# Four stacked graph-attention layers over eight batches of 1024 nodes

A Trainium2 kernel in raw Bass, and a series of changes to it. Each change is traced through the code, then its result is given.

set_up loads x_sb, turns both adjacency matrices into additive masks and builds the identities; two score_layer calls and two gat_layer calls then update x_sb in place, and finish stores it. Each layer is software pipelined: every engine runs the same `pre`, `body` and `last` parts over a list of steps, and on PE each step runs the preparation of later maps before values for u and scores for a later u. PE fills the wk, s2 and acc banks of PSUM, ACT and DVE evacuate them, ACT takes exponentials, DVE and GpSimd normalise and combine, and SP refills the value slots v_sl (and in score_layer the stacks st_q and st_k) by DMA. Slots alternate by map number, and inside a layer all order between engines, and within one engine where a buffer is reused, comes from semaphore counts such as v_in, p_done, av_done and acc_free.

## The inputs

The reference program's inputs, by name, type and shape:

~~~text
x: float32 [8, 1024, 128]
adj: int32 [1024, 1024]
L0_gnn_Ws: float32 [128, 64]
L0_gnn_Wt: float32 [128, 64]
L0_gnn_Wc: float32 [128, 128]
L1_gnn_Wq: float32 [128, 128]
L1_gnn_Wk: float32 [128, 128]
L1_gnn_Wv: float32 [128, 128]
L1_gnn_Wo: float32 [128, 128]
L1_gnn_bo: float32 [128]
L2_gnn_W: float32 [128, 128]
L2_gnn_a: float32 [256, 1]
L2_gnn_node_weights: float32 [1024]
L2_gnn_node_bias: float32 [1024]
L2_gnn_ln_gamma: float32 [128]
L2_gnn_ln_beta: float32 [128]
L3_gnn_W: float32 [128, 128]
L3_gnn_a: float32 [256, 1]
~~~

## The kernel

This version passes the check below. Parts that the changes do not touch are left out, as marked.

~~~python
from contextlib import ExitStack
import numpy as np
import concourse.bass as bass
from concourse import mybir
from concourse.alu_op_type import AluOpType as ALU
ACT = mybir.ActivationFunctionType
F32, F16, BF16, I32 = mybir.dt.float32, mybir.dt.float16, mybir.dt.bfloat16, mybir.dt.int32
P = 128
B = 8
N = 1024
D = 128
T = N // P
HALF = 512
BIG = 1.0e30
EPS = 1e-5
SPLIT = 64.0
VSCALE = 256.0
SHIFT = 1024.0
PBIAS = float(12 * np.log(2.0))
ALPHA = 0.2
def build(nc, x, adj, adj_t, w_st, w_c, w_q, w_k, w_v, w_o, b_o, w_2, a_2, nw, nb, gamma, beta, w_3, w_3t, a_3, out):
    with ExitStack() as ctx:
        x_sb = ctx.enter_context(nc.sbuf_tensor("x_sb", [P, B * T, D], F32))
        mask_a = ctx.enter_context(nc.sbuf_tensor("mask_a", [P, T, N], BF16))
        mask_t = ctx.enter_context(nc.sbuf_tensor("mask_t", [P, T, N], BF16))
        ident_f = ctx.enter_context(nc.sbuf_tensor("ident_f", [P, P], F32))
        ident_b = ctx.enter_context(nc.sbuf_tensor("ident_b", [P, P], BF16))
        ident_h = ctx.enter_context(nc.sbuf_tensor("ident_h", [P, P], F16))
        shared = dict(x_sb=x_sb, mask_a=mask_a, mask_t=mask_t, ident_f=ident_f, ident_b=ident_b, ident_h=ident_h)
        set_up(nc, x, adj, adj_t, **shared)
        score_layer(nc, Score("L0", heads=1, maps=2, work_banks=1, rot=2, pool=(3,)),
                    dict(qk=[w_st], v=w_c), **shared)
        score_layer(nc, Score("L1", heads=4, maps=4, work_banks=2, rot=4, pool=(1, 4, 7)),
                    dict(qk=[w_q, w_k], v=w_v, o=w_o, b=b_o), **shared)
        gat_layer(nc, Gat("L2", gated=True), dict(v=w_2, s=a_2, gate=nw, shift=nb, gamma=gamma, beta=beta), **shared)
        gat_layer(nc, Gat("L3", gated=False), dict(v=w_3, vt=w_3t, s=a_3), **shared)
        finish(nc, x_sb, out)
def set_up(nc, x, adj, adj_t, x_sb, mask_a, mask_t, ident_f, ident_b, ident_h):
    RING = 4
    with ExitStack() as ctx:
        ring = ctx.enter_context(nc.sbuf_tensor("adj_ring", [P, RING, N], I32))
        x_in = ctx.enter_context(nc.semaphore("x_in"))
        adj_in = [ctx.enter_context(nc.semaphore(f"adj_in{r}")) for r in range(RING)]
        masked = ctx.enter_context(nc.semaphore("masked"))
        blank = ctx.enter_context(nc.semaphore("blank"))
        block = ctx.enter_context(nc.Block())
        @block.sync
        def _(sp):
            for k in range(2 * T):
                if k >= RING:
                    sp.wait_ge(masked, k - RING + 1)
                src = (adj, adj_t)[k // T]
                nc.sync.dma_start(ring[:, k % RING], src[(k % T) * P:(k % T + 1) * P, :]).then_inc(adj_in[k % RING], 16)
        @block.scalar
        def _(act):
            for b in range(B):
                nc.scalar.dma_start(x_sb[:, b * T:(b + 1) * T], x[b].rearrange("(t p) d -> p t d", p=P)).then_inc(x_in, 16)
            act.wait_ge(x_in, 16 * B)
        @block.vector
        def _(dve):
            for k in range(2 * T):
                dve.wait_ge(adj_in[k % RING], 16 * (k // RING + 1))
                nc.vector.tensor_scalar((mask_a, mask_t)[k // T][:, k % T], ring[:, k % RING], 0.0, -BIG,
                                        ALU.is_le, ALU.mult).then_inc(masked, 1)
        @block.gpsimd
        def _(pool):
            for ident in (ident_f, ident_b, ident_h):
                nc.gpsimd.memset(ident[:], 0.0).then_inc(blank, 1)
            for k, ident in enumerate((ident_f, ident_b, ident_h)):
                pool.wait_ge(blank, k + 1)
                nc.gpsimd.affine_select(out=ident[:], in_=ident[:], compare_op=ALU.not_equal, fill=1.0,
                                        base=0, pattern=[[-1, P]], channel_multiplier=1)
class Score:
    def __init__(self, name, heads, maps, work_banks, rot, pool):
        self.name, self.heads, self.maps, self.work_banks, self.rot, self.pool = name, heads, maps, work_banks, rot, pool
        self.batches = maps // heads
# ... lines 77 to 88 left out
    def norm_at(self, part, s, later=0):
# ... lines 90 to 92 left out
        return m if t == 0 and m >= 0 and (part != "last" or m < self.maps) else None
    def work(self, part, s):
        prologue = [("T", 0), ("T", 1)] + [("QK", k) for k in range(self.projections)] + [("V", 0), ("V", 1)]
        got = []
# ... lines 97 to 123 left out
def rsqrt_steps(pool, nc, mean_var, rvar, guess, rstd, root_s, done, var_ready, tick):
    NEWTON = 4
    WAITS = 3 + 4 * NEWTON - 1
# ... lines 127 to 148 left out
def score_layer(nc, sc, w, x_sb, mask_a, mask_t, ident_f, ident_b, ident_h):
    NS, S, L, dh, multi = sc.maps, sc.steps, sc.name, sc.dh, sc.multi
    PLACES = 4
    EXP_SCALE = 1.0 / SPLIT ** 2 / (float(np.sqrt(dh)) if multi else 1.0)
    KH = sc.projections + 2
    N_QK = len(w["qk"])
    N_ST = 1 if multi else 2
    S1_ROWS = [96] if multi else [128, 64]
    S2_ROWS = [97] if multi else [128, 65]
    USES = {part: sc.uses(part) for part in ("pre", "body", "last")}
    N_PRE, N_BODY = len(USES["pre"]), len(USES["body"])
    assert N_BODY % sc.work_banks == 0
    with ExitStack() as ctx:
        def sb(name, shape, dt):
            return ctx.enter_context(nc.sbuf_tensor(f"{L}_{name}", shape, dt))
        def ps(name, shape, dt=F32):
            return ctx.enter_context(nc.psum_tensor(f"{L}_{name}", shape, dt))
        def sem(name):
            return ctx.enter_context(nc.semaphore(f"{L}_{name}"))
        def sem_multi(name):
            return sem(name) if multi else None
        w_qk = [sb(f"w_qk{k}", [P, P], F32) for k in range(N_QK)]
        w_v = sb("w_v", [P, D], F32)
        stats = sb("stats", [P, T, 6], F32)
        mean_var = sb("mean_var", [P, T, 2], F32)
        rvar = sb("rvar", [P, T], F32)
        guess = sb("guess", [P, T], I32)
        rstd = sb("rstd", [P, T], F32)
        hn = sb("hn", [P, T, D], F32)
        h_t = sb("h_t", [P, N], F32)
        stage_hi = [sb(f"stage_hi{k}", [P, N], F16) for k in range(N_QK)]
        stage_lo = [sb(f"stage_lo{k}", [P, N], F16) for k in range(N_QK)]
        stage_v = sb("stage_v", [P, sc.heads, T, sc.vw], F16)
# ... lines 182 to 214 left out
        stat_s = sem("stat_s")
        var_ready = sem("var_ready")
        root_s = sem("root_s")
        rstd_ready = sem("rstd_ready")
        ln_ready = sem("ln_ready")
        wk_full = sem("wk_full")
        hi_done = sem("hi_done")
        h_ready = sem("h_ready")
        qk_ready = sem("qk_ready")
        v_ready = sem("v_ready")
        s1_done = sem("s1_done")
        m_row = sem("m_row")
        ot_ready = sem_multi("ot_ready")
        x_done = sem_multi("x_done")
        st_in = [sem(f"st_in{m}") for m in range(NS)]
        v_in = [sem(f"v_in{m}") for m in range(NS)]
        mx_s = sem("mx_s")
        m_col = sem("m_col")
        s2_full = sem("s2_full")
        p32_done = sem("p32_done")
        phi_done = sem("phi_done")
        plo_dve = sem("plo_dve")
        plo_pool = sem("plo_pool")
        av_done = sem("av_done")
        acc_lo = sem_multi("acc_lo")
        ep_s = sem("ep_s")
        acc_free = sem("acc_free")
        o_ready = sem_multi("o_ready")
        xb_ready = sem_multi("xb_ready")
        def map_no(i, m):
            return i * NS + m
        def batch_no(i, m):
            return i * sc.batches + m // sc.heads
        def wait_released(eng, i, kind, m, k):
            if kind == "T":
                eng.wait_ge(h_ready, 2 * (i * sc.batches + m) + k + 1)
            elif kind == "QK":
                eng.wait_ge(qk_ready, sc.projections * (i * sc.batches + m) + k + 1)
            elif kind == "V":
                eng.wait_ge(v_ready, 2 * (i * sc.batches + m) + k + 1)
            elif kind == "S1":
                eng.wait_ge(s1_done, 2 * T * map_no(i, m) + k + 1)
            elif kind == "M":
                eng.wait_ge(m_row, 2 * map_no(i, m) + k + 1)
            elif kind == "OT":
                eng.wait_ge(ot_ready, 2 * i + k + 1)
            elif kind == "WO":
                eng.wait_ge(x_done, 2 * i + k + 1)
        def use_no(part, i, n):
            return n if part == "pre" else N_PRE + i * N_BODY + n
        def bank_of(part, n):
            return (n if part == "pre" else N_PRE + n) % sc.work_banks
        def pooled(t):
            return sum(a <= t for a in sc.pool)
        def wait_low(eng, i, u):
            m, t = divmod(u, T)
            if t in sc.pool:
                eng.wait_ge(plo_pool, map_no(i, m) * pooled(T - 1) + pooled(t))
            else:
                eng.wait_ge(plo_dve, map_no(i, m) * (T - pooled(T - 1)) + t + 1 - pooled(t))
        def parts(eng, body):
            body("pre", 0, sc.pre)
            with eng.Fori(0, sc.iters - 1) as i:
                body("body", i, range(S))
            body("last", sc.iters - 1, range(S))
        def has(part, u):
            return u >= 0 and (part != "last" or u < S)
        block = ctx.enter_context(nc.Block())
        @block.sync
        def _(sp):
            for dst, src in [*zip(w_qk, w["qk"]), (w_v, w["v"])] + ([(w_o, w["o"]), (b_o, w["b"])] if multi else []):
                sp.dma_start(dst[:], src).then_inc(w_in, 16)
            sp.wait_ge(ready, 1)
            def fill_stack(i, m):
                slot, h = m % NS, m % sc.heads
                sp.wait_ge(qk_ready, sc.projections * batch_no(i, m) + sc.projections)
                if multi:
                    rows = slice(h * dh, (h + 1) * dh)
                    moves = [(st_q[slot][0], stage_hi[0], rows, 0), (st_q[slot][0], stage_hi[0], rows, dh),
                             (st_q[slot][0], stage_lo[0], rows, 2 * dh), (st_k[slot][0], stage_hi[1], rows, 0),
                             (st_k[slot][0], stage_lo[1], rows, dh), (st_k[slot][0], stage_hi[1], rows, 2 * dh)]
                else:
                    q, k = slice(0, 64), slice(64, 128)
                    moves = [(st_q[slot][0], stage_hi[0], q, 0), (st_q[slot][0], stage_lo[0], q, 64),
                             (st_k[slot][0], stage_hi[0], k, 0), (st_k[slot][0], stage_hi[0], k, 64),
                             (st_q[slot][1], stage_hi[0], q, 0), (st_k[slot][1], stage_lo[0], k, 0)]
                for dst, src, rows, at in moves:
                    sp.dma_start(dst[at:at + rows.stop - rows.start, :], src[rows, :]).then_inc(st_in[slot], 16)
            def fill_values(i, m):
                sp.wait_ge(v_ready, 2 * batch_no(i, m) + 2)
                sp.dma_start(v_sl[m % NS][:], stage_v[:, m % sc.heads]).then_inc(v_in[m % NS], 16)
            def body(part, i, steps):
                for s in steps:
                    if multi and part == "pre" and s == steps[0]:
                        for m in range(NS):
                            fill_stack(i, m)
                            fill_values(i, m)
                    elif multi and part == "body" and s in (13, 14, 21, 28):
                        m = (13, 14, 21, 28).index(s)
                        sp.wait_ge(av_done, (map_no(i, m) + 1) * T)
                        fill_stack(i, NS + m)
                        fill_values(i, NS + m)
                    elif not multi:
                        m, t = divmod(s + sc.rot + 10, T)
                        if t == 0 and m >= 0 and (part != "last" or m < NS):
                            if m >= NS:
                                sp.wait_ge(s2_full, map_no(i, m - 1) * T)
                            fill_stack(i, m)
                        m, t = divmod(s + sc.rot + 8, T)
                        if t == 0 and m >= 0 and (part != "last" or m < NS):
                            if m >= NS:
                                sp.wait_ge(av_done, map_no(i, m - 1) * T)
                            fill_values(i, m)
            parts(sp, body)
        @block.tensor
        def _(pe):
            pe.wait_ge(ready, 2)
            def take_bank(part, i, n):
# ... lines 333 to 335 left out
                elif part != "pre":
                    wait_released(pe, 0, *USES["pre"][N_PRE + back])
                    wait_released(pe, i - 1, *USES["body"][N_BODY + back])
                return wk[:, bank_of(part, n)]
            def work(part, i, n, kind, m, k):
                bank = take_bank(part, i, n)
                if kind == "T":
# ... lines 343 to 367 left out
                elif kind == "OT":
                    pe.wait_ge(o_ready, map_no(i, NS))
                    for t in range(4):
                        last = pe.transpose(bank[:, t * P:(t + 1) * P], o[:, 4 * k + t], ident_f[:])
                elif kind == "WO":
                    pe.wait_ge(ot_ready, 2 * i + k + 1)
                    for t in range(4):
                        last = pe.matmul(bank[:, t * P:(t + 1) * P], o_t[:, (4 * k + t) * P:(4 * k + t + 1) * P], w_o[:],
                                         start=(t == 0), stop=(t == 3), skip_group_check=True)
                last.then_inc(wk_full, 1)
            def values(part, i, u):
                m, t = divmod(u, T)
                slot = m % NS
                if t == 0:
                    pe.wait_ge(v_in[slot], (i + m // NS + 1) * 16)
                    pe.wait_ge(acc_free, map_no(i, m) + 1)
                pe.wait_ge(phi_done, i * S + u + 1)
                wait_low(pe, i, u)
                v = v_sl[slot]
                for n in range(T):
# ... lines 388 to 395 left out
                    last = pe.matmul(acc_tile(n, 0, dh + 1), lo, v[:, t, 0:dh + 1], start=False, stop=(t == T - 1),
                                     skip_group_check=True)
                last.then_inc(av_done, 1)
            def scores(part, i, u):
                m, t = divmod(u, T)
                slot = m % NS
# ... lines 402 to 412 left out
            def body(part, i, steps):
                n = 0
                for s in steps:
                    for kind, m, k in sc.work(part, s):
                        work(part, i, n, kind, m, k)
                        n += 1
                    if has(part, s + sc.rot):
                        values(part, i, s + sc.rot)
                    if has(part, s + sc.rot + 2):
                        scores(part, i, s + sc.rot + 2)
# ... lines 423 to 426 left out
            def work(part, i, n, kind, m, k):
                bank = wk[:, bank_of(part, n)]
                act.wait_ge(wk_full, use_no(part, i, n) + 1)
                b = i * sc.batches + m
                if kind == "T":
                    act.activation(h_t[:, k * HALF:(k + 1) * HALF], bank, ACT.Relu).then_inc(h_ready, 1)
                elif kind == "OT":
                    act.activation(o_t[:, k * HALF:(k + 1) * HALF], bank, ACT.Copy).then_inc(ot_ready, 1)
                elif kind == "QK":
                    if k == 0 and not (part == "pre" and m == 0):
                        for slot in (range(NS) if multi else [(m - 1) % NS]):
                            act.wait_ge(st_in[slot], (i + 1 if multi else i + (m - 1) // NS + 1) * 6 * 16)
                    act.activation(stage_hi[k // 2][:, k % 2 * HALF:(k % 2 + 1) * HALF], bank, ACT.Copy)\
                       .then_inc(hi_done, 1)
                elif kind == "V":
                    if k == 0 and not (part == "pre" and m == 0):
                        for slot in (range(NS) if multi else [(m - 1) % NS]):
                            act.wait_ge(v_in[slot], (i + 1 if multi else i + (m - 1) // NS + 1) * 16)
                    act.activation(stage_v[:, :, 4 * k:4 * k + 4, 0:dh].rearrange("p h t d -> p t h d"),
                                   bank.rearrange("p (t h d) -> p t h d", t=4, h=sc.heads), ACT.Copy)\
                       .then_inc(hi_done, 1)
# ... lines 448 to 461 left out
            def body(part, i, steps):
                n = 0
                for s in steps:
                    for kind, m, k in sc.work(part, s):
                        if kind in ("T", "QK", "V", "OT"):
                            work(part, i, n, kind, m, k)
                        n += 1
                    u = s + sc.rot
                    if multi and has(part, u) and u % T == T - 1:
                        low_columns(i, u // T)
                    if has(part, u + 2):
                        probabilities(part, i, u + 2)
            parts(act, body)
        @block.vector
        def _(dve):
# ... lines 477 to 495 left out
            def norm_rows(i, m):
# ... lines 497 to 499 left out
                for t in range(T):
                    dve.tensor_scalar(hn[:, t], x_sb[:, b * T + t], mean_var[:, t, 0:1], rstd[:, t:t + 1],
                                      ALU.subtract, ALU.mult).then_inc(ln_ready, 1)
            def work(part, i, n, kind, m, k):
                bank = wk[:, bank_of(part, n)]
                half = slice(k % 2 * HALF, (k % 2 + 1) * HALF)
# ... lines 506 to 516 left out
                elif kind == "S1":
# ... lines 518 to 522 left out
                    if k == 2 * T - 1:
                        dve.wait_ge(s1_done, 2 * T * (map_no(i, m) + 1))
                        dve.tensor_tensor(mx[:, g], mx_half[:, g, 0], mx_half[:, g, 1], ALU.max).then_inc(mx_s, 1)
                        dve.wait_ge(mx_s, map_no(i, m) + 1)
                        dve.tensor_scalar(mneg[:, g], mx[:, g], -1.0 / SHIFT, None, ALU.mult).then_inc(m_col, 1)
                elif kind == "M":
                    dve.wait_ge(wk_full, use_no(part, i, n) + 1)
                    dve.tensor_copy(st_q[m % NS][-1][sc.mrow:sc.mrow + 1, half], bank[sc.mrow:sc.mrow + 1, :])\
                       .then_inc(m_row, 1)
                elif kind == "WO":
                    dve.wait_ge(wk_full, use_no(part, i, n) + 1)
                    dve.wait_ge(xb_ready, i + 1)
                    xs = x_sb[:, bass.ds(i * T + 4 * k, 4)]
                    dve.tensor_tensor(xs, xs, bank.rearrange("p (t d) -> p t d", t=4), ALU.add).then_inc(x_done, 1)
            def low_parts(i, u):
                dve.wait_ge(phi_done, i * S + u + 1)
                dve.tensor_tensor(p_lo[:, u % PLACES], p32[:, u % PLACES], p_hi[:, u % PLACES], ALU.subtract)\
                   .then_inc(plo_dve, 1)
            def head_output(i, m):
                g, h = map_no(i, m), m % sc.heads
                for bank in range(sc.acc_banks):
                    dve.wait_ge(acc_lo, g * sc.acc_banks + bank + 1)
                    hi, tiles = acc_cols(bank, 0, dh)
                    dve.tensor_tensor(num[:, tiles], hi, lo_sum[:, tiles], ALU.add)
                    den, tiles = acc_cols(bank, dh, dh + 1)
                    last = dve.reciprocal(rec[:, tiles].unsqueeze(2), den)
                last.then_inc(acc_free, 1)
                dve.wait_ge(acc_free, g + 2)
                dve.tensor_tensor(o[:, :, h * dh:(h + 1) * dh], num[:], rec[:].unsqueeze(2).to_broadcast([P, T, dh]),
                                  ALU.mult).then_inc(o_ready, 1)
            def batch_output(i, m):
                g = map_no(i, m)
                dve.wait_ge(av_done, (g + 1) * T)
                for bank in range(sc.acc_banks):
                    den, tiles = acc_cols(bank, dh, dh + 1)
# ... lines 558 to 560 left out
                for t in range(T):
                    xs = x_sb[:, g * T + t]
                    last = dve.scalar_tensor_tensor(out=xs, in0=acc_tile(t, 0, dh), scalar=rec[:, t:t + 1], in1=xs,
                                                    op0=ALU.mult, op1=ALU.add)
                last.then_inc(acc_free, 1)
            def body(part, i, steps):
                n = 0
                for s in steps:
                    if sc.norm_at(part, s) is not None:
                        norm_stats(i, sc.norm_at(part, s))
                    if sc.norm_at(part, s, sc.root_lag) is not None:
                        norm_rows(i, sc.norm_at(part, s, sc.root_lag))
                    for kind, m, k in sc.work(part, s):
                        work(part, i, n, kind, m, k)
                        n += 1
                    u = s + sc.rot
                    if has(part, u + 2) and (u + 2) % T not in sc.pool:
                        low_parts(i, u + 2)
                    if has(part, u) and u % T == T - 1:
                        (head_output if multi else batch_output)(i, u // T)
            parts(dve, body)
        @block.gpsimd
        def _(pool):
            if multi:
                pool.wait_ge(w_in, 16 * (N_QK + 3))
            def low_parts(i, u):
                pool.wait_ge(phi_done, i * S + u + 1)
                pool.tensor_tensor(p_lo[:, u % PLACES], p32[:, u % PLACES], p_hi[:, u % PLACES], ALU.subtract)\
                    .then_inc(plo_pool, 1)
            inverse_root = rsqrt_steps(pool, nc, mean_var, rvar, guess, rstd, root_s, rstd_ready, var_ready, tick_pool)
            def add_bias(b):
                pool.wait_ge(ln_ready, T * (b + 1))
                xs = x_sb[:, bass.ds(b * T, T)]
                pool.tensor_tensor(xs, xs, b_o[:].unsqueeze(1).to_broadcast([P, T, D]), ALU.add).then_inc(xb_ready, 1)
            def body(part, i, steps):
                for s in steps:
                    if sc.norm_at(part, s) is not None:
                        inverse_root(i * sc.batches + sc.norm_at(part, s))
                    if multi and sc.norm_at(part, s, sc.root_lag + 1) is not None:
                        add_bias(i + sc.norm_at(part, s, sc.root_lag + 1))
                    u = s + sc.rot + 2
                    if has(part, u) and u % T in sc.pool:
                        low_parts(i, u)
            parts(pool, body)
def finish(nc, x_sb, out):
    with nc.semaphore("stored") as stored, nc.Block() as block:
        @block.sync
        def _(sp):
            for b in range(B):
                sp.dma_start(out[b].rearrange("(t p) d -> p t d", p=P), x_sb[:, b * T:(b + 1) * T]).then_inc(stored, 16)
            sp.wait_ge(stored, 16 * B)
class Gat:
    maps, steps, iters, LAG = 2, 2 * T, B // 2, 2
    def __init__(self, name, gated):
        self.name, self.gated = name, gated
        self.pre = list(range(-16, 0))
        first = -13 if gated else -11
        self.order = {first: [("T", 0), ("T", 1)], first + 1: [("V", 0), ("V", 1)],
                      -8: [("SB", 0), ("SB", 1)], -7: [("SC", 0), ("SA", 0), ("SA", 1)],
                      -2: [("CR", 0), ("CR", 1)]}
        if gated:
            self.order[-9] = [("T2", 0), ("T2", 1)]
        self.first = first
    def lead(self, part, s, n):
        m, t = divmod(s + self.LAG + n, T)
        return m if t == 0 and m >= 0 and (part != "last" or m < self.maps) else None
    def work(self, part, s):
        return [(kind, self.lead(part, s, -at), k) for at in sorted(self.order, reverse=True)
                if self.lead(part, s, -at) is not None for kind, k in self.order[at]]
    def uses(self, part):
        steps = self.pre if part == "pre" else range(self.steps)
        return [g for s in steps for g in self.work(part, s)]
def gat_layer(nc, sc, w, x_sb, mask_a, mask_t, ident_f, ident_b, ident_h):
    S, L, gated, NS = sc.steps, sc.name, sc.gated, sc.maps
    PLACES = 4
    USES = {part: sc.uses(part) for part in ("pre", "body", "last")}
    N_PRE, N_BODY = len(USES["pre"]), len(USES["body"])
    VW = D + 1
    APB = 3
    ACC_BANKS = -(-T // APB)
    with ExitStack() as ctx:
        def sb(name, shape, dt):
            return ctx.enter_context(nc.sbuf_tensor(f"{L}_{name}", shape, dt))
        def ps(name, shape, dt=F32):
            return ctx.enter_context(nc.psum_tensor(f"{L}_{name}", shape, dt))
        def sem(name):
            return ctx.enter_context(nc.semaphore(f"{L}_{name}"))
        def sem_gated(name):
            return sem(name) if gated else None
        w_v = sb("w_v", [P, D], F32)
        w_s = sb("w_s", [P, 2], F32)
        w_r = sb("w_r", [P, 2, P], F32)
        stats = sb("stats", [P, T, 6], F32)
        mean_var = sb("mean_var", [P, T, 2], F32)
        rvar = sb("rvar", [P, T], F32)
        guess = sb("guess", [P, T], I32)
        rstd = sb("rstd", [P, T], F32)
        hn = sb("hn", [P, T, D], F32)
        h_t = sb("h_t", [P, N], F32)
        stage_v = sb("stage_v", [P, T, VW], F32)
        v_sl = [sb(f"v{m}", [P, T, VW], F32) for m in range(2)]
# ... lines 662 to 688 left out
            neg = sb("neg", [P, T, D], F32)
        else:
            w_vt, a_s = sb("w_vt", [P, D], F32), sb("a_s", [P, 2], F32)
            v_t = h_t
        s2 = ps("s2", [P, 2, N])
        wk = ps("wk", [P, HALF])
        acc = ps("acc", [P, ACC_BANKS, HALF])
        def acc_tile(t, a, b):
            return acc[:, t // APB, t % APB * VW + a:t % APB * VW + b]
        w_in = sem("w_in")
        ready = sem("ready")
        fold = sem("fold")
        tick_dve, tick_pool, tick_sp = sem("tick_dve"), sem("tick_pool"), sem("tick_sp")
        stat_s = sem("stat_s")
        var_ready = sem("var_ready")
        root_s = sem("root_s")
        rstd_ready = sem("rstd_ready")
        ln_dve = sem("ln_dve")
        ln_ready = sem("ln_ready") if gated else ln_dve
        wk_full = sem("wk_full")
        h_ready = sem("h_ready")
        v_ready = sem("v_ready")
        st2_s = sem_gated("st2_s")
        var2_ready = sem_gated("var2_ready")
        root2_s = sem_gated("root2_s")
        rstd2_ready = sem_gated("rstd2_ready")
        n2_ready = sem_gated("n2_ready")
        gb_s = sem_gated("gb_s")
        staged = sem("staged") if gated else v_ready
        per_stage = 1 if gated else 2
        t2_ready = sem_gated("t2_ready")
        sc_ready = sem("sc_ready")
        sb_ready = sem("sb_ready")
        sa_ready = sem("sa_ready")
        cr_ready = sem("cr_ready")
        v_in = [sem(f"v_in{m}") for m in range(2)]
        g_done = sem("g_done")
        top_s = sem("top_s")
        c_ready = sem("c_ready")
        s2_full = sem("s2_full")
        r_done = sem("r_done")
        z_done = sem("z_done")
        p_done = sem("p_done")
        av_done = sem("av_done")
        rec_s = sem_gated("rec_s")
        x_out = sem_gated("x_out")
        acc_free = sem("acc_free")
        neg_s = sem_gated("neg_s")
        elu_ready = sem_gated("elu_ready")
        xa_s = sem("xa_s")
        def wait_released(eng, i, kind, m, k):
            b = i * NS + m
            if kind == "T":
                eng.wait_ge(h_ready, 2 * b + k + 1)
            elif kind == "V":
                eng.wait_ge(v_ready, 2 * b + k + 1)
            elif kind == "T2":
                eng.wait_ge(t2_ready, 2 * b + k + 1)
            elif kind == "SC":
                eng.wait_ge(sc_ready, b + 1)
            elif kind == "SB":
                eng.wait_ge(sb_ready, 2 * b + k + 1)
            elif kind == "SA":
                eng.wait_ge(sa_ready, 2 * b + k + 1)
            elif kind == "CR":
                eng.wait_ge(cr_ready, 2 * b + k + 1)
        def use_no(part, i, n):
            return n if part == "pre" else N_PRE + i * N_BODY + n
        def parts(eng, body):
            body("pre", 0, sc.pre)
            with eng.Fori(0, sc.iters - 1) as i:
                body("body", i, range(S))
            body("last", sc.iters - 1, range(S))
        def has(part, u):
            return u >= 0 and (part != "last" or u < S)
        block = ctx.enter_context(nc.Block())
        @block.sync
        def _(sp):
            loads = [(w_v, w["v"])]
            loads += [(w_s, w["s"]), (gate, w["gate"]), (shift, w["shift"]), (gamma, w["gamma"]), (beta, w["beta"])] \
                if gated else [(w_vt, w["vt"]), (a_s, w["s"])]
            for dst, src in loads:
                sp.dma_start(dst[:], src).then_inc(w_in, 16)
            sp.wait_ge(ready, 2)
            def body(part, i, steps):
                for s in steps:
                    m = sc.lead(part, s, 6)
                    if m is not None:
                        sp.wait_ge(staged, per_stage * (i * NS + m + 1))
                        sp.sem_inc(tick_sp, 1)
                        if part != "pre":
                            sp.wait_ge(acc_free, i * NS + m)
                        sp.dma_start(v_sl[m % 2][:], stage_v[:]).then_inc(v_in[m % 2], 16)
            parts(sp, body)
        @block.tensor
        def _(pe):
            if gated:
                pe.wait_ge(ready, 3)
            else:
                pe.wait_ge(w_in, 16 * 3)
                pe.matmul(wk[:, 0:2], w_vt[:], a_s[:], start=True, stop=True).then_inc(fold, 1)
                pe.wait_ge(ready, 3)
            def work(part, i, n, kind, m, k):
                b = i * NS + m
                if n > 0:
                    wait_released(pe, i, *USES[part][n - 1])
                elif part != "pre":
                    wait_released(pe, 0, *USES["pre"][-1])
                    wait_released(pe, i - 1, *USES["body"][-1])
                half = slice(k * HALF, (k + 1) * HALF)
                if kind in ("T", "T2"):
                    src = hn if kind == "T" else stage_v
                    if kind == "T":
                        pe.wait_ge(ln_ready, b + 1)
                    else:
                        pe.wait_ge(staged, b + 1)
                    for t in range(4):
                        last = pe.transpose(wk[:, t * P:(t + 1) * P], src[:, 4 * k + t, 0:D], ident_f[:])
                elif kind == "V":
                    pe.wait_ge(h_ready, 2 * b + 2)
                    for t in range(4):
                        last = pe.matmul(wk[:, t * P:(t + 1) * P], h_t[:, (4 * k + t) * P:(4 * k + t + 1) * P], w_v[:],
                                         start=(t == 0), stop=(t == 3), skip_group_check=True)
                elif kind == "SC":
                    for t in range(T):
                        last = pe.matmul(wk[:, 2 * t:2 * t + 2], v_t[:, t * P:(t + 1) * P], w_s[:], start=(t == 0),
                                         stop=(t == T - 1), skip_group_check=True)
                elif kind == "SB":
                    if gated:
                        pe.wait_ge(t2_ready, 2 * b + 2)
                    last = pe.matmul(wk[:], w_r[:, 1], v_t[:, half], start=True, stop=True)
                elif kind == "SA":
                    last = pe.matmul(wk[:], w_r[:, 0], v_t[:, half], start=True, stop=True)
                elif kind == "CR":
                    pe.wait_ge(c_ready, b + 1)
                    for t in range(4):
                        last = pe.matmul(wk[0:1, t * P:(t + 1) * P], c_col[:, m % 2, 4 * k + t:4 * k + t + 1], ident_h[:],
                                         start=(t == 0), stop=(t == 3), skip_group_check=True)
                last.then_inc(wk_full, 1)
            def values(part, i, u):
                m, t = divmod(u, T)
                if t == 0:
                    pe.wait_ge(v_in[m % 2], (i + m // 2 + 1) * 16)
                    pe.wait_ge(acc_free, i * NS + m + 1)
                pe.wait_ge(p_done, i * S + u + 1)
                for n in range(T):
                    last = pe.matmul(acc_tile(n, 0, VW), p[:, u % PLACES, n * P:(n + 1) * P], v_sl[m % 2][:, t],
                                     start=(t == 0 and n % APB == 0), stop=(t == T - 1), skip_group_check=True)
                last.then_inc(av_done, 1)
            def scores(part, i, u):
                m, t = divmod(u, T)
                if u >= 2:
# ... lines 841 to 847 left out
            def body(part, i, steps):
                n = 0
                for s in steps:
                    for kind, m, k in sc.work(part, s):
                        work(part, i, n, kind, m, k)
                        n += 1
                    if has(part, s):
                        values(part, i, s)
                    if has(part, s + sc.LAG):
                        scores(part, i, s + sc.LAG)
            parts(pe, body)
        @block.scalar
        def _(act):
            act.wait_ge(ready, 3)
            def work(part, i, n, kind, m, k):
                act.wait_ge(wk_full, use_no(part, i, n) + 1)
                b = i * NS + m
                half = slice(k * HALF, (k + 1) * HALF)
                if kind == "T":
                    act.activation(h_t[:, half], wk[:], ACT.Copy if gated else ACT.Relu).then_inc(h_ready, 1)
                elif kind == "V":
                    dst = raw if gated else stage_v
                    if not gated and k == 0 and not (part == "pre" and m == 0):
                        act.wait_ge(v_in[(m - 1) % 2], (i + (m - 1) // 2 + 1) * 16)
                    act.activation(dst[:, 4 * k:4 * k + 4, 0:D], wk[:].rearrange("p (t d) -> p t d", t=4), ACT.Copy)\
                       .then_inc(v_ready, 1)
                elif kind == "T2":
                    act.activation(v_t[:, half], wk[:], ACT.Copy).then_inc(t2_ready, 1)
                elif kind == "SC":
                    if m >= 2:
                        act.wait_ge(p_done, (b - 1) * T)
                    cols = wk[:, 0:2 * T].rearrange("p (t s) -> p t s", s=2)
                    act.activation(s1_col[:, m % 2].unsqueeze(2), cols[:, :, 0:1], ACT.Copy)
                    act.activation(s2_rise[:, m % 2].unsqueeze(2), cols[:, :, 1:2], ACT.Copy, scale=1.0 - ALPHA)
                    act.activation(s2_slope[:, m % 2].unsqueeze(2), cols[:, :, 1:2], ACT.Copy, scale=ALPHA)\
                       .then_inc(sc_ready, 1)
                elif kind == "SB":
                    act.activation(s2_all[:, m % 2, half], wk[:], ACT.Copy).then_inc(sb_ready, 1)
                elif kind == "SA":
                    act.activation(s1_all[:, m % 2, half], wk[:], ACT.Copy).then_inc(sa_ready, 1)
                elif kind == "CR":
                    act.activation(c_row[:, m % 2, half], wk[0:1, :], ACT.Copy).then_inc(cr_ready, 1)
            def rises(i, u):
# ... lines 891 to 895 left out
            def probabilities(i, u):
                m, t = divmod(u, T)
                act.wait_ge(z_done, i * S + u + 1)
                act.activation(p[:, u % PLACES], z[:, u % PLACES], ACT.Exp, bias=s2_slope[:, m % 2, t:t + 1])\
                   .then_inc(p_done, 1)
            def elu(i, m):
                act.wait_ge(acc_free, i * NS + m + 2)
                act.activation(neg[:], hp[:], ACT.Relu, scale=-1.0).then_inc(neg_s, 1)
                act.wait_ge(neg_s, i * NS + m + 1)
                act.activation(neg[:], neg[:], ACT.Exp, scale=-1.0).then_inc(elu_ready, 1)
            def body(part, i, steps):
                n = 0
                for s in steps:
                    for kind, m, k in sc.work(part, s):
                        work(part, i, n, kind, m, k)
                        n += 1
                    if has(part, s + sc.LAG):
                        rises(i, s + sc.LAG)
                    if has(part, s + sc.LAG - 1):
                        probabilities(i, s + sc.LAG - 1)
                    if gated and has(part, s) and s % T == T - 1:
                        elu(i, s // T)
            parts(act, body)
        @block.vector
        def _(dve):
            dve.memset(ones[:], 1.0).then_inc(acc_free, 1)
            dve.wait_ge(acc_free, 1)
            dve.sem_inc(ready, 1)
            dve.memset(stage_v[:, :, D], 1.0).then_inc(ready, 1)
# ... lines 925 to 944 left out
            def norm_rows(i, m):
# ... lines 946 to 951 left out
                if not gated:
                    last.then_inc(ln_dve, 1)
                    return
                last.then_inc(rec_s, 1)
                dve.wait_ge(rec_s, b + 1)
                for t in range(T):
                    last = dve.tensor_scalar(hn[:, t], hn[:, t], 0.0, gate[:, t:t + 1], ALU.max, ALU.mult)
                last.then_inc(ln_dve, 1)
            def project_stats(i, m):
                b = i * NS + m
                dve.wait_ge(v_ready, 2 * b + 2)
                for t in range(T):
                    last = dve.bn_stats(stats2[:, t], raw[:, t])
                last.then_inc(st2_s, 1)
                dve.wait_ge(st2_s, b + 1)
                dve.sem_inc(tick_dve, 1)
                for t in range(T):
                    last = dve.bn_aggr(mean_var2[:, t], stats2[:, t])
                last.then_inc(var2_ready, 1)
            def project_rows(i, m):
                b = i * NS + m
                dve.wait_ge(rstd2_ready, b + 1)
                for t in range(T):
                    last = dve.tensor_scalar(raw[:, t], raw[:, t], mean_var2[:, t, 0:1], rstd2[:, t:t + 1],
                                             ALU.subtract, ALU.mult)
                last.then_inc(n2_ready, 1)
            def neighbours(i, m, t):
                b = i * NS + m
# ... lines 980 to 1002 left out
            def output(i, m):
                b = i * NS + m
                dve.wait_ge(av_done, (b + 1) * T)
                for bank in range(ACC_BANKS):
                    n = min(APB, T - bank * APB)
# ... lines 1008 to 1026 left out
            def body(part, i, steps):
                for s in steps:
                    for at, act_on in ((14 if gated else 12, norm_stats), (13 if gated else 11, norm_rows)):
                        if sc.lead(part, s, at) is not None:
                            act_on(i, sc.lead(part, s, at))
                    if gated and sc.lead(part, s, 11) is not None:
                        project_stats(i, sc.lead(part, s, 11))
                    if gated and sc.lead(part, s, 10) is not None:
                        project_rows(i, sc.lead(part, s, 10))
                    for at in (6, 5, 4, 3):
                        if sc.lead(part, s, at) is not None:
                            for t in (2 * (6 - at), 2 * (6 - at) + 1):
                                neighbours(i, sc.lead(part, s, at), t)
                    if has(part, s + sc.LAG):
                        sums(i, s + sc.LAG)
                    if has(part, s) and s % T == T - 1:
                        output(i, s // T)
# ... lines 1044 to 1076 left out
def kernel(x, adj, L0_gnn_Ws, L0_gnn_Wt, L0_gnn_Wc, L1_gnn_Wq, L1_gnn_Wk, L1_gnn_Wv, L1_gnn_Wo, L1_gnn_bo, L2_gnn_W,
# ... lines 1078 to 1080 left out
    def rows(v):
        return np.broadcast_to(np.asarray(v)[None, :], (P, len(v)))
# ... lines 1083 to 1094 left out
    args = {k: nc.dram_tensor(k, v.shape, mybir.dt.from_np(v.dtype), kind="ExternalInput").ap() for k, v in arrays.items()}
    out = nc.dram_tensor("out", (B, N, D), F32, kind="ExternalOutput").ap()
# ... lines 1097 to 1099 left out
~~~

## The check

Each version is built for the chip and then run in the instruction-level simulator with its race detector on. The run must end, and the outputs must be finite and agree with the reference within bounds. A version can fail by a data race (a PSUM bank conflict among them), a semaphore race, a deadlock, NaN or inf, wrong values, a read of memory that it has not written, or a refusal by the build. The simulator fills memory that was never written with NaN and refuses most reads of bytes that still belong to an earlier tile.

## Change 1, to the kernel above

This one passes the check and is taken as given; a later change starts from it.

~~~diff
--- before.py
+++ after.py
@@ -224,8 +224,8 @@
         v_ready = sem("v_ready")
         s1_done = sem("s1_done")
         m_row = sem("m_row")
-        ot_ready = sem_multi("ot_ready")
-        x_done = sem_multi("x_done")
+        ot_ready = sem("ot_ready")
+        x_done = sem("x_done")
         st_in = [sem(f"st_in{m}") for m in range(NS)]
         v_in = [sem(f"v_in{m}") for m in range(NS)]
         mx_s = sem("mx_s")
~~~

## Change 2, on top of change 1

~~~diff
--- before.py
+++ after.py
@@ -165,8 +165,6 @@
             return ctx.enter_context(nc.psum_tensor(f"{L}_{name}", shape, dt))
         def sem(name):
             return ctx.enter_context(nc.semaphore(f"{L}_{name}"))
-        def sem_multi(name):
-            return sem(name) if multi else None
         w_qk = [sb(f"w_qk{k}", [P, P], F32) for k in range(N_QK)]
         w_v = sb("w_v", [P, D], F32)
         stats = sb("stats", [P, T, 6], F32)
@@ -236,11 +234,11 @@
         plo_dve = sem("plo_dve")
         plo_pool = sem("plo_pool")
         av_done = sem("av_done")
-        acc_lo = sem_multi("acc_lo")
+        acc_lo = sem("acc_lo")
         ep_s = sem("ep_s")
         acc_free = sem("acc_free")
-        o_ready = sem_multi("o_ready")
-        xb_ready = sem_multi("xb_ready")
+        o_ready = sem("o_ready")
+        xb_ready = sem("xb_ready")
         def map_no(i, m):
             return i * NS + m
         def batch_no(i, m):
@@ -645,8 +643,6 @@
             return ctx.enter_context(nc.psum_tensor(f"{L}_{name}", shape, dt))
         def sem(name):
             return ctx.enter_context(nc.semaphore(f"{L}_{name}"))
-        def sem_gated(name):
-            return sem(name) if gated else None
         w_v = sb("w_v", [P, D], F32)
         w_s = sb("w_s", [P, 2], F32)
         w_r = sb("w_r", [P, 2, P], F32)
@@ -698,7 +694,7 @@
         w_in = sem("w_in")
         ready = sem("ready")
         fold = sem("fold")
-        tick_dve, tick_pool, tick_sp = sem("tick_dve"), sem("tick_pool"), sem("tick_sp")
+        tick_dve, tick_pool = sem("tick_dve"), sem("tick_pool")
         stat_s = sem("stat_s")
         var_ready = sem("var_ready")
         root_s = sem("root_s")
@@ -708,15 +704,15 @@
         wk_full = sem("wk_full")
         h_ready = sem("h_ready")
         v_ready = sem("v_ready")
-        st2_s = sem_gated("st2_s")
-        var2_ready = sem_gated("var2_ready")
-        root2_s = sem_gated("root2_s")
-        rstd2_ready = sem_gated("rstd2_ready")
-        n2_ready = sem_gated("n2_ready")
-        gb_s = sem_gated("gb_s")
+        st2_s = sem("st2_s")
+        var2_ready = sem("var2_ready")
+        root2_s = sem("root2_s")
+        rstd2_ready = sem("rstd2_ready")
+        n2_ready = sem("n2_ready")
+        gb_s = sem("gb_s")
         staged = sem("staged") if gated else v_ready
         per_stage = 1 if gated else 2
-        t2_ready = sem_gated("t2_ready")
+        t2_ready = sem("t2_ready")
         sc_ready = sem("sc_ready")
         sb_ready = sem("sb_ready")
         sa_ready = sem("sa_ready")
@@ -730,11 +726,11 @@
         z_done = sem("z_done")
         p_done = sem("p_done")
         av_done = sem("av_done")
-        rec_s = sem_gated("rec_s")
-        x_out = sem_gated("x_out")
+        rec_s = sem("rec_s")
+        x_out = sem("x_out")
         acc_free = sem("acc_free")
-        neg_s = sem_gated("neg_s")
-        elu_ready = sem_gated("elu_ready")
+        neg_s = sem("neg_s")
+        elu_ready = sem("elu_ready")
         xa_s = sem("xa_s")
         def wait_released(eng, i, kind, m, k):
             b = i * NS + m
@@ -775,8 +771,7 @@
                     m = sc.lead(part, s, 6)
                     if m is not None:
                         sp.wait_ge(staged, per_stage * (i * NS + m + 1))
-                        sp.sem_inc(tick_sp, 1)
-                        if part != "pre":
+                        if m >= NS:
                             sp.wait_ge(acc_free, i * NS + m)
                         sp.dma_start(v_sl[m % 2][:], stage_v[:]).then_inc(v_in[m % 2], 16)
             parts(sp, body)
~~~

The change makes the sem_multi and sem_gated semaphores unconditionally, drops sem_multi, sem_gated and tick_sp, and limits the acc_free wait before gat_layer's v_sl DMA to m >= NS. Two things are to be checked: whether no remaining line refers to sem_multi, sem_gated or tick_sp, and whether the DMA into v_sl[1] for m == 1 comes after the previous iteration's values has finished reading that slot.

The three remaining sem_multi lines and the eleven sem_gated lines become plain sem calls, and ot_ready and x_done already were in the version it starts from. tick_sp goes in its allocation and in `sp.sem_inc(tick_sp, 1)` together. No printed use is left behind, so the names resolve.

`sc.lead(part, s, 6)` is divmod(s + 8, 8), so a loop pass has m = 1 at s = 0 and m = 2 at s = 8. NS is 2, and m = 1 now skips the acc_free wait. In pass 1 this DMA writes map 3 into v_sl[1] after `staged` reaches 4. SP's last acc_free wait, at s = 8 of pass 0, asked for 2.

values(8) to values(15) of pass 0 read v_sl[1]. T2 for map 3 falls at step 13 of pass 0, where PE itself runs `pe.wait_ge(staged, b + 1)` with b + 1 = 4, and PE's body puts work before values. So staged is 4 before values(13), values(14) and values(15) issue. No wait that SP has made asks for map 1's values, so the DMA is free to overwrite v_sl[1] ahead of the last of map 1's reads, a data race.

Verdict: it fails with a data race.

Result: the version failed with a data race.

~~~text
RaceCondition: Single-core race (core 0)
WRITE(L2_v1) without proper synchronization with prior op READ(L2_v1) which is PE instruction #8868, but this WRITE is only synchronized with PE instructions through #8852. The current op is SDMA packets on HWDGE queue of SP (qSPDynamicHW) engines 0,1,2,3,4,5,6,7,8,9,10,11,12,13,14,15 (#312 on engine 0).
Prior Instruction I-8260 :  PE Matmult out=[dt.float32@L2_acc_set+1153:[[1536, 128], [1, 129]]] in=[dt.float32@L2_v1_set+516:[[1032, 128], [1, 129]], dt.float32@L2_p_set+896:[[4096, 128], [1, 128]]] start_tensor_calc=False stop_tensor_calc=False tile_size=(128, 128) tile_position=(0, 0)  update:S[L2_av_done]++1
[cut]
~~~

## Change 3, to the kernel above

This one passes the check and is taken as given; a later change starts from it.

~~~diff
--- before.py
+++ after.py
@@ -236,11 +236,11 @@
         plo_dve = sem("plo_dve")
         plo_pool = sem("plo_pool")
         av_done = sem("av_done")
-        acc_lo = sem_multi("acc_lo")
+        acc_lo = sem("acc_lo")
         ep_s = sem("ep_s")
         acc_free = sem("acc_free")
-        o_ready = sem_multi("o_ready")
-        xb_ready = sem_multi("xb_ready")
+        o_ready = sem("o_ready")
+        xb_ready = sem("xb_ready")
         def map_no(i, m):
             return i * NS + m
         def batch_no(i, m):
~~~

## Change 4, on top of change 3

~~~diff
--- before.py
+++ after.py
@@ -165,8 +165,6 @@
             return ctx.enter_context(nc.psum_tensor(f"{L}_{name}", shape, dt))
         def sem(name):
             return ctx.enter_context(nc.semaphore(f"{L}_{name}"))
-        def sem_multi(name):
-            return sem(name) if multi else None
         w_qk = [sb(f"w_qk{k}", [P, P], F32) for k in range(N_QK)]
         w_v = sb("w_v", [P, D], F32)
         stats = sb("stats", [P, T, 6], F32)
@@ -224,8 +222,8 @@
         v_ready = sem("v_ready")
         s1_done = sem("s1_done")
         m_row = sem("m_row")
-        ot_ready = sem_multi("ot_ready")
-        x_done = sem_multi("x_done")
+        ot_ready = sem("ot_ready")
+        x_done = sem("x_done")
         st_in = [sem(f"st_in{m}") for m in range(NS)]
         v_in = [sem(f"v_in{m}") for m in range(NS)]
         mx_s = sem("mx_s")
@@ -616,7 +614,7 @@
         self.pre = list(range(-16, 0))
         first = -13 if gated else -11
         self.order = {first: [("T", 0), ("T", 1)], first + 1: [("V", 0), ("V", 1)],
-                      -8: [("SB", 0), ("SB", 1)], -7: [("SC", 0), ("SA", 0), ("SA", 1)],
+                      -8: [("SC", 0), ("SB", 0), ("SB", 1)], -7: [("SA", 0), ("SA", 1)],
                       -2: [("CR", 0), ("CR", 1)]}
         if gated:
             self.order[-9] = [("T2", 0), ("T2", 1)]
@@ -645,8 +643,6 @@
             return ctx.enter_context(nc.psum_tensor(f"{L}_{name}", shape, dt))
         def sem(name):
             return ctx.enter_context(nc.semaphore(f"{L}_{name}"))
-        def sem_gated(name):
-            return sem(name) if gated else None
         w_v = sb("w_v", [P, D], F32)
         w_s = sb("w_s", [P, 2], F32)
         w_r = sb("w_r", [P, 2, P], F32)
@@ -698,7 +694,7 @@
         w_in = sem("w_in")
         ready = sem("ready")
         fold = sem("fold")
-        tick_dve, tick_pool, tick_sp = sem("tick_dve"), sem("tick_pool"), sem("tick_sp")
+        tick_dve, tick_pool = sem("tick_dve"), sem("tick_pool")
         stat_s = sem("stat_s")
         var_ready = sem("var_ready")
         root_s = sem("root_s")
@@ -708,15 +704,15 @@
         wk_full = sem("wk_full")
         h_ready = sem("h_ready")
         v_ready = sem("v_ready")
-        st2_s = sem_gated("st2_s")
-        var2_ready = sem_gated("var2_ready")
-        root2_s = sem_gated("root2_s")
-        rstd2_ready = sem_gated("rstd2_ready")
-        n2_ready = sem_gated("n2_ready")
-        gb_s = sem_gated("gb_s")
+        st2_s = sem("st2_s")
+        var2_ready = sem("var2_ready")
+        root2_s = sem("root2_s")
+        rstd2_ready = sem("rstd2_ready")
+        n2_ready = sem("n2_ready")
+        gb_s = sem("gb_s")
         staged = sem("staged") if gated else v_ready
         per_stage = 1 if gated else 2
-        t2_ready = sem_gated("t2_ready")
+        t2_ready = sem("t2_ready")
         sc_ready = sem("sc_ready")
         sb_ready = sem("sb_ready")
         sa_ready = sem("sa_ready")
@@ -730,11 +726,11 @@
         z_done = sem("z_done")
         p_done = sem("p_done")
         av_done = sem("av_done")
-        rec_s = sem_gated("rec_s")
-        x_out = sem_gated("x_out")
+        rec_s = sem("rec_s")
+        x_out = sem("x_out")
         acc_free = sem("acc_free")
-        neg_s = sem_gated("neg_s")
-        elu_ready = sem_gated("elu_ready")
+        neg_s = sem("neg_s")
+        elu_ready = sem("elu_ready")
         xa_s = sem("xa_s")
         def wait_released(eng, i, kind, m, k):
             b = i * NS + m
@@ -775,9 +771,8 @@
                     m = sc.lead(part, s, 6)
                     if m is not None:
                         sp.wait_ge(staged, per_stage * (i * NS + m + 1))
-                        sp.sem_inc(tick_sp, 1)
-                        if part != "pre":
-                            sp.wait_ge(acc_free, i * NS + m)
+                        if m >= NS:
+                            sp.wait_ge(av_done, (i * NS + m - 1) * T)
                         sp.dma_start(v_sl[m % 2][:], stage_v[:]).then_inc(v_in[m % 2], 16)
             parts(sp, body)
         @block.tensor
@@ -810,12 +805,12 @@
                         last = pe.matmul(wk[:, t * P:(t + 1) * P], h_t[:, (4 * k + t) * P:(4 * k + t + 1) * P], w_v[:],
                                          start=(t == 0), stop=(t == 3), skip_group_check=True)
                 elif kind == "SC":
+                    if gated:
+                        pe.wait_ge(t2_ready, 2 * b + 2)
                     for t in range(T):
                         last = pe.matmul(wk[:, 2 * t:2 * t + 2], v_t[:, t * P:(t + 1) * P], w_s[:], start=(t == 0),
                                          stop=(t == T - 1), skip_group_check=True)
                 elif kind == "SB":
-                    if gated:
-                        pe.wait_ge(t2_ready, 2 * b + 2)
                     last = pe.matmul(wk[:], w_r[:, 1], v_t[:, half], start=True, stop=True)
                 elif kind == "SA":
                     last = pe.matmul(wk[:], w_r[:, 0], v_t[:, half], start=True, stop=True)
@@ -874,8 +869,6 @@
                 elif kind == "T2":
                     act.activation(v_t[:, half], wk[:], ACT.Copy).then_inc(t2_ready, 1)
                 elif kind == "SC":
-                    if m >= 2:
-                        act.wait_ge(p_done, (b - 1) * T)
                     cols = wk[:, 0:2 * T].rearrange("p (t s) -> p t s", s=2)
                     act.activation(s1_col[:, m % 2].unsqueeze(2), cols[:, :, 0:1], ACT.Copy)
                     act.activation(s2_rise[:, m % 2].unsqueeze(2), cols[:, :, 1:2], ACT.Copy, scale=1.0 - ALPHA)
~~~

The change makes the remaining sem_multi and sem_gated semaphores unconditional, drops tick_sp, moves SC ahead of SB with the t2_ready wait, removes SC's p_done wait and guards the v_sl DMA by av_done for m >= NS. Two things are to be checked: whether the DMA into v_sl[1] for m == 1 follows that slot's last read, and whether SC writes s1_col, s2_rise and s2_slope after map b - 2's last reads.

m = 1 falls at s = 0 of a pass and `if m >= NS:` excludes it. In pass 1 the DMA into v_sl[1] waits for staged >= 4, a count that PE's T2 also needs at step 13 of pass 0, before values(13) to values(15) read that slot. This is a fault, but SP gets there only behind its av_done >= 8 wait for m = 2. That count needs values(7), hence probabilities(7).

SC now sits at -8, so m = 2 falls at step 6 of pass 0 and writes slot 0, map 0's. ACT's step 5 issues T2, then rises(7) and probabilities(6). Step 6 begins with SC, whose only wait is wk_full. PE's SC stands behind t2_ready, which covers ACT up to the second T2 and not rises(7) after it.

So the write of s2_rise[:, 0] is unordered against map 0's last rise, a data race. The next write replaces s2_slope[:, 0], and probabilities(7), later in step 6, takes map 2's slope for map 0. Both precede the v_sl[1] DMA.

Verdict: it fails with a data race.

Result: the version failed with a data race.

~~~text
RaceCondition: Single-core race (core 0)
WRITE(L2_s2_rise) without proper synchronization with prior op READ(L2_s2_rise) which is Activation instruction #890, but this WRITE is only synchronized with Activation instructions through #889.
Prior Instruction I-8706 : ACT Activation out=[dt.float32@L2_r_set+3072:[[4096, 128], [1, 1024]]] in=[dt.float32@L2_s1_all_set:[[2048, 128], [1, 1024]], dt.float32@L2_s2_rise_set+7:[[16, 128], [1, 1]], 0.8, 0] func=ActivationFunctionType.Relu  update:S[L2_r_done]++1
Current Instruction I-8715 : ACT Activation out=[dt.float32@L2_s2_rise_set:[[16, 128], [1, 8]]] in=[dt.float32@L2_wk_set+1:[[512, 128], [2, 8]], 0, 0.8, 0] func=ActivationFunctionType.Copy 
~~~

## Change 5, to the kernel above

~~~diff
--- before.py
+++ after.py
@@ -814,8 +814,6 @@
                         last = pe.matmul(wk[:, 2 * t:2 * t + 2], v_t[:, t * P:(t + 1) * P], w_s[:], start=(t == 0),
                                          stop=(t == T - 1), skip_group_check=True)
                 elif kind == "SB":
-                    if gated:
-                        pe.wait_ge(t2_ready, 2 * b + 2)
                     last = pe.matmul(wk[:], w_r[:, 1], v_t[:, half], start=True, stop=True)
                 elif kind == "SA":
                     last = pe.matmul(wk[:], w_r[:, 0], v_t[:, half], start=True, stop=True)
@@ -874,8 +872,6 @@
                 elif kind == "T2":
                     act.activation(v_t[:, half], wk[:], ACT.Copy).then_inc(t2_ready, 1)
                 elif kind == "SC":
-                    if m >= 2:
-                        act.wait_ge(p_done, (b - 1) * T)
                     cols = wk[:, 0:2 * T].rearrange("p (t s) -> p t s", s=2)
                     act.activation(s1_col[:, m % 2].unsqueeze(2), cols[:, :, 0:1], ACT.Copy)
                     act.activation(s2_rise[:, m % 2].unsqueeze(2), cols[:, :, 1:2], ACT.Copy, scale=1.0 - ALPHA)
~~~

The change removes the gated t2_ready wait before the SB matmul and the p_done wait before the SC activations in gat_layer. Two things are to be checked: whether the waits of wait_released that remain place SB's read of v_t after both T2 activations, and whether all reads of s1_col, s2_rise and s2_slope for map b - 2 precede SC's writes to that slot.

Steps 5 and 6 of a loop pass hold T2 and SB for m = 2, and no other entry of `order` falls between them. wk is one bank, and PE's work begins with `wait_released(pe, i, *USES[part][n - 1])`. Before SB 0 the previous use is T2 with k = 1, so PE waits for t2_ready >= 2 * b + 2, the count of the deleted line. SB still reads v_t after both T2 activations.

SC for m = 2 falls at step 7 and writes slot 0. ACT's step 6 issues SB 0, SB 1, rises(8) and probabilities(7), which reads s2_slope[:, 0, 7:8] as its bias. SC's remaining wait is wk_full. PE's SC waits for SB 1's release, sb_ready, and PE has seen p_done only up to 7, from values(6); it asks for 8 in values(7), behind SC.

No semaphore therefore orders probabilities(7) before SC's write of s2_slope, a data race. ScalarE's queue is strict FIFO by the Trainium skill's TensorE page, and two activations stand between, but the check asks for a wait that covers the read, or an explicit drain, between the read and the write, and neither is left.

Verdict: it fails with a data race.

Result: the version failed with a data race.

~~~text
RaceCondition: Single-core race (core 0)
WRITE(L2_s2_slope) without proper synchronization with prior op READ(L2_s2_slope) which is Activation instruction #895, but this WRITE is only synchronized with Activation instructions through #893.
Prior Instruction I-8732 : ACT Activation wait:S[L2_z_done]>=R[Activation_tmp_8729] out=[dt.float32@L2_p_set+3072:[[4096, 128], [1, 1024]]] in=[dt.float32@L2_z_set+3072:[[4096, 128], [1, 1024]], dt.float32@L2_s2_slope_set+7:[[16, 128], [1, 1]], 1, 0] func=ActivationFunctionType.Exp  update:S[L2_p_done]++1
Current Instruction I-8738 : ACT Activation out=[dt.float32@L2_s2_slope_set:[[16, 128], [1, 8]]] in=[dt.float32@L2_wk_set+1:[[512, 128], [2, 8]], 0, 0.2, 0] func=ActivationFunctionType.Copy  update:S[L2_sc_ready]++1
~~~
